# A change to a kernel

A Trainium2 kernel in raw Bass. Each change is traced through the code before it is run; then its result is given, and at the end why.

## The inputs

From the reference program:

~~~python
kernel_name = 'mk_sandwich_d1_jaxref_r4_6669b2'
~~~

The reference program's inputs, by name, type and shape:

~~~text
L0_attn_x: float32 [8, 512, 256]
L0_attn_w_q: float32 [256, 1024]
L0_attn_w_kv: float32 [256, 2048]
L0_attn_w_out: float32 [1024, 256]
L0_attn_b_out: float32 [256]
L0_attn_scale: float32 [1, 16, 1, 1]
L0_ffn_w1_w: float32 [1024, 256]
L0_ffn_w1_s: float32 [1024]
L0_ffn_w2_w: float32 [1024, 256]
L0_ffn_w2_s: float32 [1024]
L0_ffn_h1_w: float32 [1024, 1024]
L0_ffn_h1_s: float32 [1024]
L0_ffn_h2_w: float32 [1024, 1024]
L0_ffn_h2_s: float32 [1024]
L0_ffn_w3_w: float32 [256, 1024]
L0_ffn_w3_s: float32 [256]
~~~

## The kernel

This version passes the check below. Parts that the changes do not touch are left out, as marked.

~~~python
import concourse.bass as bass
from concourse import mybir
from contextlib import ExitStack
import numpy as np
B, S, D, H, DH = 8, 512, 256, 16, 64
HP = H // 2
NT = S // 128
HID = 1024
KH = HID // 128
EPS = 1e-5
TINY = 1e-24
TOP = 80.0
NG = B * H
NP = B * HP
NQ = B * 4
NU = 2 * NG
LAG = 3
SLOTS = NU + 13
FLAG_AT, BRANCH_AT = 237, NU - 1
f32, f32r, i32 = mybir.dt.float32, mybir.dt.float32r, mybir.dt.int32
ALU, ACT, AX = mybir.AluOpType, mybir.ActivationFunctionType, mybir.AxisListType
class Queue:
    def __init__(self, engine, sems):
        self.e, self.sems, self.seen = engine, sems, {}
    def wait_ge(self, name, value):
        if value > self.seen.get(name, 0):
            self.e.wait_ge(self.sems[name], value)
            self.seen[name] = value
class Semaphores(dict):
    def __init__(self, nc, ctx):
        super().__init__()
        self.nc, self.ctx = nc, ctx
    def __missing__(self, name):
        self[name] = self.ctx.enter_context(self.nc.semaphore("s_" + name))
        return self[name]
WPOS = {n: n + 1 for n in range(8)}
WOPOS = {k: k + 9 for k in range(4)}
WQ = {0: 2, 1: 4, 2: 6, 3: 8}
SPLITS = (9, 10, 13, 14)
WO_ALL = 12
def slot(i):
    g, c = divmod(i, 2)
    return g, c, g // H, i % 8, i < NU
def tiles_of(i):
    todo = {6: [(i // 8 + 2, 0)], 0: [(i // 8 + 1, 1)], 1: [(i // 8 + 1, 2)], 2: [(i // 8 + 1, 3)]}.get(i % 8, [])
    return [NT * Q + t for Q, t in todo if Q < NQ]
def values_of(i):
    Q = i // 8 + 1
    return 2 * Q + i % 8 - 3 if i % 8 in (3, 4) and Q < NQ else None
def pair_of(i):
    if i in (NU - 9, NU - 8):
        return NP - 1 if i == NU - 9 else None
    n = 2 * (i // 8) + {0: 1, 4: 2}.get(i % 8, NP)
    return n if n < NP else None
def taken_of(i):
    return {NU - 9: None, NU - 8: NP - 1}.get(i, pair_of(i))
def part_of(i):
    Q, r = (i - 17) // 8, i % 8
    return (Q, r - 1) if r in (1, 2) and 0 <= Q < NQ else None
def bank_plan():
    order = [(u, -2) for u in [("x", 0), ("x", 1), ("qk", NT - 1), ("v", 0), ("v", 1)]]
    order.append((("qk", NT), -1))
    for i in range(SLOTS):
        b = slot(i)[2]
        order += [(("qk", u), i) for u in tiles_of(i)]
        if values_of(i) is not None:
            order.append((("v", values_of(i)), i))
# ... lines 68 to 77 left out
    order += [(("x3", n), SLOTS + n) for n in range(2, 2 * B)]
    held = {"qk": 2.4, "v": 1.9, "Tk": 1.5, "Tq": 1.8, "x": 1.7, "y": 1.6, "flag": 1.5, "x3": 1}
    plan, last, free = {}, {}, {0: -3, 1: -3, 2: -3}
    for n, (user, i) in enumerate(order):
        bank = user[1] % 2 if user[0] == "x3" else min(free, key=free.get)
        plan[user] = bank, last.get(bank)
        last[bank], free[bank] = user, i + n / len(order) + (held[user[0]] if i >= 0 else 1 if user[0] == "qk" else 0)
    return plan
PLAN = bank_plan()
def qk_bank(M, u):
    return (M.FB[2], M.FB[3], M.OB[:, :])[u] if u < NT - 1 else M.G[PLAN["qk", u][0]][:, :]
def turn_bank(M, n, j):
    if n == 0 or n == 1 and j == 0:
        return M.OB[:, :] if n else M.FB[j]
    return M.G[PLAN["Tk" if j else "Tq", n][0]][:, :]
def copies(n, odd):
    return 16 * (n // 2 + (1 if n % 2 or odd else 0))
def wait_bank(q, user):
    bank, before = PLAN[user]
    if before is not None:
        kind, n = before
        if kind == "x":
            q.wait_ge("xh", n + 1)
            q.wait_ge("xl", n + 1)
        elif kind == "qk":
            q.wait_ge("qkn", n + 1)
        elif kind == "v":
            q.wait_ge("vh", 2 * (n + 1))
            q.wait_ge("vl", 2 * (n + 1))
        elif kind == "Tq":
            q.wait_ge("thq", n + 1)
            q.wait_ge("tlq", n + 1)
        elif kind == "Tk":
            q.wait_ge("thk", n + 1)
            q.wait_ge("tlk", n + 1)
        elif kind == "y":
            q.wait_ge("yb", n + 1)
        elif kind == "flag":
            q.wait_ge("flag", 1)
        elif kind == "x3":
            q.wait_ge("xh3", n - 1)
            q.wait_ge("xl3", n - 1)
    return bank
def free_quad(q, Q):
    q.wait_ge("v", 4 * (Q + 1))
    q.wait_ge("qk", NT * (Q + 1))
def free0(q):
    q.wait_ge("v", 4 * 4 * B)
    q.wait_ge("qk", NQ * NT)
def free1(q):
    free0(q)
    q.wait_ge("Tq", NP)
    q.wait_ge("Tk", NP)
def free2(q):
    q.wait_ge("pv", NU)
    q.wait_ge("ph", NU)
    q.wait_ge("pl", NU)
    q.wait_ge("ssum", NQ * NT)
def free3(q):
    q.wait_ge("out", 2 * NQ)
    q.wait_ge("on", 2 * NP)
    q.wait_ge("nl", NP)
PIECES = 22
F3, F4, F5 = 4, 12, 20
LOADS = (224, 225, 232, 233, 240, 241, 250, 253, 256, 257, 258, 259)
LOOKS = (16,) + tuple(32 * b + r for b in range(7) for r in (24, 27, 33))
COUNTS = (20,) + tuple(32 * b + r for b in range(7) for r in (26, 30, 38))
RAWS = tuple(8 * q + 1 for q in range(1, 28) if q == 4 or q % 4)
def invert_slot(n):
    return 4 * n + 8
def normal_slot(n):
    return 4 * n + 11
def low_slot(n):
    return normal_slot(n) + 1
def pairs(slot_of, i):
    return [n for n in range(NP) if slot_of(n) == i]
def grp(b, n, m):
    return 32 * b + (2 * m + 2 if n == 0 else 8 + 8 * n + m + 1)
def hcount(b, n, m):
    return 24 * b + 8 * n + m + 1
def last_bank(M, b, t):
    if b == B - 1:
        return (M.WB + M.TB)[t][:, 0:256]
    return M.WB[t // 2][:, (t % 2) * 256:(t % 2) * 256 + 256]
def wait_last(q, b, n):
    if n == 0:
        q.wait_ge("w3", NT * b)
    else:
        q.wait_ge("grp", grp(b, n - 1, KH - 1))
def sync_program(q, M):
    e, S = q.e, q.sems
    stage = M.stage
    def load_x(b):
        if b:
            q.wait_ge("xT", 2 * b)
        if b == B:
            q.wait_ge("x1", 16)
        for ts in (slice(0, 2), slice(2, 4)) if b == 0 else (slice(0, 4),):
            e.dma_start(M.xt[:, ts, :], M.x[b][:, ts, :] if b < B else M.x1[0]).then_inc(S["x0" if ts.stop == 2 else "x"], 16)
    def load_w(n):
        if n == 6:
            q.wait_ge("wh", WPOS[2])
            q.wait_ge("wl", WPOS[2])
        e.dma_start(stage[n], M.wqkv[:, n % 2, n // 2, :]).then_inc(S[f"wld{n}"], 16)
    def load_wo(k):
        if k >= 2:
            q.wait_ge("wh", WOPOS[k - 2])
            q.wait_ge("wl", WOPOS[k - 2])
        e.dma_start(M.ostage[k % 2], M.wout[:, 2 * k:2 * k + 2, :]).then_inc(S[f"wldo{k}"], 16)
    def stack(n, odd):
        g, own = 2 * n + odd, slice(64 * odd, 64 * odd + 64)
        to = M.stack[:, g % 3, :, :].bitcast(f32)
        for name in ("thk", "thq", "tlk", "tlq"):
            q.wait_ge(name, n + 1)
        if g >= 3:
            q.wait_ge("s", 2 * (g - 2))
        e.dma_start(to[0:64, :, :], M.turned[own, 1:4, :].bitcast(f32)).then_inc(S[f"k{n % 2}{odd}0"], 16)
        e.dma_start(to[64:128, 0:2, :], M.turned[own, 0:3:2, :].bitcast(f32)).then_inc(S[f"k{n % 2}{odd}1"], 16)
    def take_sums(g):
        n, odd = divmod(g, 2)
        row, to = slice(64 - odd, 65 - odd), slice(64 * odd, 64 * odd + 64)
        q.wait_ge("ev", g + 1)
        q.wait_ge("rp", n - 1)
        e.dma_start(M.Dp[to, n % 2, :], M.Ev[row, g % 4, :].rearrange("p (a b) -> p a b", b=8)
                    ).then_inc(S[f"dp{n % 2}{odd}"], 16)
    def store_rec(n):
        q.wait_ge("rp", n + 1)
        e.dma_start(M.rows[n], M.Rp[:, n % 2, :]).then_inc(S[f"rw{n % 2}"], 16)
    def spread_rec(n):
        q.wait_ge(f"rw{n % 2}", 16 * (n // 2 + 1))
        q.wait_ge("on", 2 * n)
        for odd in range(2):
            row = M.rows[n][64 * odd:64 * odd + 64, :].rearrange("a b -> (a b)").unsqueeze(0)
            e.dma_start(M.Rb[64 * odd:64 * odd + 64, :], row.to_broadcast([64, 512])
                        ).then_inc(S[f"rb{n % 2}{odd}"], 16)
    def load_xr(b):
        q.wait_ge("x1", 16 * b)
        q.wait_ge("cnt", min(3 * b + 4, PIECES))
        e.dma_start(M.xr[:, :, :], M.x[b]).then_inc(S["xr"], 16)
    def load_piece(n):
        (free2 if n < F5 else free3)(q)
        q.wait_ge("raw", 16 * PIECES)
        e.dma_start(M.place[n].bitcast(f32), M.raw[n]).then_inc(S[f"f{n}"], 16)
    def store_x1(b):
        q.wait_ge("x1r", NT * b + NT)
        e.dma_start(M.x1[b], M.xr[:, :, :]).then_inc(S["x1"], 16)
    def load_xv(b):
        if b >= 2:
            q.wait_ge(f"store{b % 2}", 16 * (b // 2))
        q.wait_ge("x1", 16 * (b + 1))
        free1(q)
        e.dma_start(M.xv[:, b % 2, :, :], M.x1[b]).then_inc(S[f"x1{b % 2}"], 16)
# ... lines 230 to 276 left out
def pool_program(q, M):
    e, S = q.e, q.sems
    e.memset(M.ident[:, :], 0.0).then_inc(S["c0"])
    e.memset(M.half[:, :], -0.5).then_inc(S["c0"])
    e.memset(M.ones[:, :], 1.0).then_inc(S["one"])
    for part, value in enumerate((1.0, 0.0)):
        e.memset(M.V[:, :, part, 64:65].bitcast(f32), value).then_inc(S["vc"])
    q.wait_ge("c0", 2)
    e.affine_select(out=M.ident[:, :], in_=M.ident[:, :], compare_op=ALU.not_equal, fill=1.0, base=0,
                    pattern=[[-1, 128]], channel_multiplier=1).then_inc(S["c1"])
    q.wait_ge("vc", 2)
    q.wait_ge("c1", 1)
    e.memset(M.stack[64:128, :, 2, :].bitcast(f32), 0.0).then_inc(S["tz"])
    q.wait_ge("tz", 1)
    def norm_root(b):
        q.wait_ge("ve", b + 1)
        e.tensor_tensor(M.rd[:, :], M.ve[:, :], M.half[:, 0:NT], ALU.pow).then_inc(S["rd"])
    def head_root(u):
        ss, rs, qd = M.ss[:, u % 4, :], M.rs[:, u % 4, :], (u // NT) % 4
        q.wait_ge("ssum", u + 1)
        e.tensor_scalar_max(ss, ss, TINY).then_inc(S["smax"])
        q.wait_ge("smax", u + 1)
        q.wait_ge("qkn", u - 3)
        e.tensor_tensor(rs, ss, M.half[:, 0:8], ALU.pow).then_inc(S["rs"])
        q.wait_ge("rs", u + 1)
        q.wait_ge("eq", 3)
        e.tensor_tensor(rs, rs, M.eq[:, qd, :, :, :].rearrange("p b c d -> p (b c d)"), ALU.mult).then_inc(S["rq"])
    def first_roots(u, pair):
        own = slice(4 * pair, 4 * pair + 4)
        ss, rs = M.ss[:, u:u + 2, own], M.rs[:, u:u + 2, own]
        if pair == 0:
            q.wait_ge("ssum", u + 2)
            e.tensor_scalar_max(M.ss[:, u:u + 2, :], M.ss[:, u:u + 2, :], TINY).then_inc(S["smax"], 2)
        q.wait_ge("smax", u + 2)
        e.tensor_tensor(rs, ss, M.half[:, 0:8].rearrange("p (a b) -> p a b", a=2), ALU.pow
                        ).then_inc(S["rs" if pair else "rsa"], 2)
        q.wait_ge("rs" if pair else "rsa", u + 2)
        q.wait_ge("eq", 3)
        for t in (u, u + 1):
            e.tensor_tensor(M.rs[:, t, own], M.rs[:, t, own], M.eq[:, 0, pair, :, :].rearrange("p c d -> p (c d)"),
                            ALU.mult).then_inc(S["rq" if pair else "rqa"])
    def o_high(n):
        q.wait_ge("on", 2 * n + 2)
        q.wait_ge("out", 2 * (n // 2))
        e.tensor_copy(M.nh[:, n % 2, :], M.on[:, :]).then_inc(S["nh"])
    def out_root(b):
        q.wait_ge("ve2", b + 1)
        e.tensor_tensor(M.rd2[:, :], M.ve2[:, :], M.half[:, 0:NT], ALU.pow).then_inc(S["rd2"])
    def ln1b(b, t):
        q.wait_ge("rd", b + 1)
        e.tensor_scalar(M.xt[:, t, :], M.xt[:, t, :], M.mv[:, t, 0:1], M.rd[:, t:t + 1],
                        ALU.subtract, ALU.mult).then_inc(S["xn"])
    def add_x(b, t):
        q.wait_ge("yn", NT * b + t + 1)
        q.wait_ge("xr", 16 * (b + 1))
        e.tensor_tensor(M.xr[:, t, :], M.xr[:, t, :], M.y[:, t, :], ALU.add).then_inc(S["x1r"])
    def norm_root3(b):
        q.wait_ge("ve3", b)
        e.tensor_tensor(M.rd[:, :], M.ve[:, :], M.half[:, 0:NT], ALU.pow).then_inc(S["rd3"])
    def out_root4(b):
        q.wait_ge("ve4", b + 1)
        e.tensor_tensor(M.rd2[:, :], M.ve2[:, :], M.half[:, 0:NT], ALU.pow).then_inc(S["rd4"])
    def last_root(t):
        q.wait_ge("ve4", B + t)
        e.tensor_tensor(M.rd2[:, t:t + 1], M.ve2[:, t:t + 1], M.half[:, 0:1], ALU.pow).then_inc(S["rd4"])
    def store(b):
        q.wait_ge("x2", NT * b + NT)
        e.dma_start(M.out[b], M.xv[:, b % 2, :, :]).then_inc(S[f"store{b % 2}"], 16)
    norm_root(0)
    for pair in range(2):
        first_roots(0, pair)
        first_roots(2, pair)
    head_root(NT)
    for i in range(SLOTS):
# ... lines 351 to 378 left out
                if n == 2 and b + 1 < B and m == 2:
                    norm_root3(b + 1)
    for t in range(NT):
        last_root(t)
    q.wait_ge(f"store{B % 2}", 16 * (B // 2))
    q.wait_ge(f"store{(B - 1) % 2}", 16 * (B // 2 - 1))
    q.wait_ge("last", 32)
def act_program(q, M):
    e, S = q.e, q.sems
    e.dma_start(M.bb[:, :], M.bout).then_inc(S["bb"], 16)
    e.dma_start(M.es[:, :], M.scale).then_inc(S["sc"], 16)
    q.wait_ge("sc", 16)
    e.activation(M.es[:, :], M.es[:, :], ACT.Exp).then_inc(S["es"])
    def x_high(b, k):
        bank = PLAN["x", 2 * b + k][0]
        q.wait_ge("xT", 2 * b + k + 1)
        q.wait_ge("v", 16 * b)
        e.activation(M.xh[:, k, :], M.G[bank][:, :], ACT.Copy).then_inc(S["xh"])
    def split_w(n):
        qd, k = divmod(n, 2)
        q.wait_ge(f"wld{n}", 16)
        e.activation(M.wh[:, qd, k, :], M.stage[n], ACT.Copy).then_inc(S["wh"])
    def split_wo(k):
        q.wait_ge(f"wldo{k}", 16)
        e.activation(M.oh[:, 2 * k:2 * k + 2, :], M.ostage[k % 2], ACT.Copy).then_inc(S["wh"])
    def square(u):
        q.wait_ge("qk", u + 1)
        q.wait_ge("ssum", u)
        e.activation(M.sq[:, :], qk_bank(M, u), ACT.Square).then_inc(S["sq"])
    def v_high(n):
        bank = PLAN["v", n][0]
        q.wait_ge("v", 2 * n + 2)
        q.wait_ge("pv", 8 * (n // 2 - 1))
        for src, hi, lo in M.v_move(bank, n):
            e.activation(hi, src, ACT.Copy).then_inc(S["vh"])
    def turn_high(n, j):
        q.wait_ge("Tk" if j else "Tq", n + 1)
        wait_stacked(q, n - 1)
        e.activation(M.turned[:, 1 if j else 2, :], turn_bank(M, n, j), ACT.Copy).then_inc(S["thk" if j else "thq"])
    def exp(i):
        q.wait_ge("s", i + 1)
        q.wait_ge("sh", 2)
        q.wait_ge("pl", i - 1)
        q.wait_ge("wl", WPOS[1])
        h = (i // 2) % H
        e.activation(M.P[:, i % 2, :], M.SB[i % 2][:, :], ACT.Exp, bias=M.sh[:, h:h + 1]).then_inc(S["exp"])
    def p_high(u):
        q.wait_ge("exp", u + 1)
        q.wait_ge("pv", u - 3)
        e.activation(M.Ph[:, u % 4, :], M.P[:, u % 2, :], ACT.Copy).then_inc(S["ph"])
    def evacuate(g):
        q.wait_ge("pv", 2 * g + 2)
        q.wait_ge("on", 2 * (g // 2 - 1))
        q.wait_ge("wl", WPOS[6])
        e.activation(M.Ev[:, g % 4, :], M.OB[:, :], ACT.Copy).then_inc(S["ev"])
    def copy_piece(n):
        raw, src = M.raw[n], M.pieces[n]
        e.dma_start(raw, src).then_inc(S["raw"], 16)
    def load_piece(n):
        free_quad(q, NQ - 4 + n // 3)
        q.wait_ge("raw", 16 * PIECES)
        e.dma_start(M.place[n].bitcast(f32), M.raw[n]).then_inc(S[f"f{n}"], 16)
    def look_piece(n):
        q.wait_ge("wh", WO_ALL)
        q.wait_ge("wl", WO_ALL)
        q.wait_ge("x1", 16 * (max(n - 1, 0) // 3))
        q.wait_ge("cnt", n)
        e.dma_start(M.flat_look, M.pieces[n].rearrange("p a b -> p (a b)")).then_inc(S["look"], 16)
    def x3_high(b):
        for k in range(2):
            bank = PLAN["x3", 2 * b + k][0]
            q.wait_ge("xT3", 2 * b + k - 1)
            q.wait_ge("grp", grp(b - 1, 0, KH - 1))
            e.activation(M.xh3[:, k, :], M.TB[bank][:, :], ACT.Copy).then_inc(S["xh3"])
    def gate(b, n, m):
        u = m % 2
        q.wait_ge("grp", grp(b, n, m))
        q.wait_ge("cst", 64)
        if n == 0:
            q.wait_ge("ed", 8 * b + m - 1)
            free1(q)
            e.activation(M.gg[:, u, :], M.FB[(2 * m) % 4][:, :], ACT.Silu,
                         scale=M.sc["s1"][:, m:m + 1]).then_inc(S["ea"])
        else:
            q.wait_ge("hl", hcount(b, n, m) - 2)
            e.activation(M.hr[:, u, :], M.FB[m % 4][:, :], ACT.Gelu,
                         scale=M.sc["t1" if n == 1 else "t2"][:, m:m + 1]).then_inc(S["ea"])
    def high0(b, m):
        q.wait_ge("ed", 8 * b + m + 1)
        q.wait_ge("w3", NT * b)
        (free3 if b % 2 else free2)(q)
        e.activation(M.hh[b % 2][:, m, :], M.hr[:, m % 2, :], ACT.Copy).then_inc(S["hh0"])
    split_w(0)
    split_w(1)
    x_high(0, 0)
    x_high(0, 1)
    square(0)
    square(1)
    split_w(2)
    square(2)
    square(3)
    split_w(3)
    v_high(0)
    v_high(1)
    turn_high(0, 1)
    turn_high(0, 0)
    square(NT)
    for i in range(SLOTS):
        g, c, b, r, live = slot(i)
        if b < B and i % 32 == 22:
            x_high(b + 1, 0)
            x_high(b + 1, 1)
        if i == 1:
            turn_high(1, 1)
            turn_high(1, 0)
        if live:
            exp(i)
            p_high(i)
        if i % 2 == 0 and 0 <= i // 2 - 2 < NG:
            evacuate(i // 2 - 2)
        if i < 4:
            split_w(4 + i)
        if i in SPLITS:
            split_wo(SPLITS.index(i))
        for u in tiles_of(i):
            square(u)
        if values_of(i) is not None:
            v_high(values_of(i))
        if i and taken_of(i) is not None:
            turn_high(taken_of(i), 1)
# ... lines 509 to 532 left out
def wait_stacked(q, n):
    if n == 0:
        q.wait_ge("s", 2)
    if n >= 0:
        for odd in range(2):
            for part in range(2):
                q.wait_ge(f"k{n % 2}{odd}{part}", copies(n, odd))
def vector_program(q, M):
    e, S = q.e, q.sems
    def scales():
        e.memset(M.eq[:, :, :, :, :].rearrange("p a b c d -> p (a b c d)"), 1.0).then_inc(S["eq"])
        q.wait_ge("es", 1)
        for j in range(2):
            q.wait_ge("eq", 1)
            e.tensor_copy(M.eq[:, :, j, 0, :], M.es[:, :].rearrange("p (a b d) -> p a b d", a=4, b=2)[:, :, j, :]
                          ).then_inc(S["eq"])
        e.tensor_scalar(M.sh[:, :], M.es[:, :], -1.0, TOP, ALU.mult, ALU.add).then_inc(S["sh"])
        q.wait_ge("sh", 1)
        e.tensor_scalar_min(M.sh[:, :], M.sh[:, :], 0.0).then_inc(S["sh"])
    def stats(src, t, st, mv, name, n):
        e.bn_stats(st[:, t, :], src).then_inc(S[name + "a"])
        q.wait_ge(name + "a", n)
        e.bn_aggr(mv[:, t, :], st[:, t, :]).then_inc(S[name + "b"])
    def ln1(b, t):
        q.wait_ge("x0" if b == 0 and t < 2 else "x", 16 * (b + 1))
        q.wait_ge("xn", NT * b)
        stats(M.xt[:, t, :], t, M.st, M.mv, "ln1", NT * b + t + 1)
        if t == NT - 1:
            q.wait_ge("ln1b", NT * b + NT)
            e.tensor_scalar_add(M.ve[:, :], M.mv[:, :, 1], EPS).then_inc(S["ve"])
    def ln1b(b, t):
        q.wait_ge("rd", b + 1)
        e.tensor_scalar(M.xt[:, t, :], M.xt[:, t, :], M.mv[:, t, 0:1], M.rd[:, t:t + 1],
                        ALU.subtract, ALU.mult).then_inc(S["xn"])
    def x_low(b, k):
        bank = PLAN["x", 2 * b + k][0]
        q.wait_ge("xh", 2 * b + k + 1)
        q.wait_ge("v", 16 * b)
        e.tensor_tensor(M.xl[:, k, :], M.G[bank][:, :], M.xh[:, k, :].bitcast(f32), ALU.subtract).then_inc(S["xl"])
    def split_w(n):
        qd, k = divmod(n, 2)
        q.wait_ge("wh", WPOS[n])
        e.tensor_tensor(M.wl[:, qd, k, :], M.stage[n], M.wh[:, qd, k, :].bitcast(f32),
                        ALU.subtract).then_inc(S["wl"])
    def split_wo(k):
        o = slice(2 * k, 2 * k + 2)
        q.wait_ge("wh", WOPOS[k])
        e.tensor_tensor(M.ol[:, o, :], M.ostage[k % 2], M.oh[:, o, :].bitcast(f32), ALU.subtract).then_inc(S["wl"])
    def head_sums(u):
        q.wait_ge("sq", u + 1)
        q.wait_ge("rs", u - 3)
        e.reduce_sum(M.ss[:, u % 4, :], M.sq[:, :].rearrange("p (h d) -> p h d", d=DH), AX.X).then_inc(S["ssum"])
    def head_scale(u):
        Q, t = divmod(u, NT)
        r = M.rs[:, u % 4, :].unsqueeze(2).to_broadcast([128, 8, DH])
        q.wait_ge("rq", u + 1)
        q.wait_ge("Tq", 2 * Q - 2)
        q.wait_ge("Tk", 2 * Q - 2)
        e.tensor_tensor(M.qk[:, Q % 2, t, :].rearrange("p (h d) -> p h d", d=DH),
                        qk_bank(M, u).rearrange("p (h d) -> p h d", d=DH), r, ALU.mult).then_inc(S["qkn"])
    def first_scale(t, pair):
        cols = slice(256 * pair, 256 * pair + 256)
        r = M.rs[:, t, 4 * pair:4 * pair + 4].unsqueeze(2).to_broadcast([128, 4, DH])
        q.wait_ge("rq" if pair else "rqa", t + 1)
        e.tensor_tensor(M.qk[:, 0, t, cols].rearrange("p (h d) -> p h d", d=DH),
                        qk_bank(M, t)[:, cols].rearrange("p (h d) -> p h d", d=DH), r, ALU.mult
                        ).then_inc(S["qkn" if pair else "qkna"])
    def v_low(n):
        bank = PLAN["v", n][0]
        q.wait_ge("vh", 2 * n + 2)
        q.wait_ge("pv", 8 * (n // 2 - 1))
        for src, hi, lo in M.v_move(bank, n):
            e.tensor_tensor(lo, src, hi.bitcast(f32), ALU.subtract).then_inc(S["vl"])
    def turn_low(n, j):
        q.wait_ge("thk" if j else "thq", n + 1)
        wait_stacked(q, n - 1)
        high, low = (1, 0) if j else (2, 3)
        e.tensor_tensor(M.turned[:, low, :], turn_bank(M, n, j), M.turned[:, high, :].bitcast(f32), ALU.subtract
                        ).then_inc(S["tlk" if j else "tlq"])
    def p_low(u):
        q.wait_ge("ph", u + 1)
        q.wait_ge("pv", u - 3)
        e.tensor_tensor(M.Pl[:, u % 4, :], M.P[:, u % 2, :], M.Ph[:, u % 4, :].bitcast(f32),
                        ALU.subtract).then_inc(S["pl"])
    def invert(n):
        for odd in range(2):
            q.wait_ge(f"dp{n % 2}{odd}", 16 * (n // 2 + 1))
        if n >= 2:
            q.wait_ge(f"rw{n % 2}", 16 * (n // 2))
        e.reciprocal(M.Rp[:, n % 2, :], M.Dp[:, n % 2, :]).then_inc(S["rp"])
    def normal(n):
        q.wait_ge("nl", n)
        for odd in range(2):
            own = slice(64 * odd, 64 * odd + 64)
            q.wait_ge(f"rb{n % 2}{odd}", 16 * (n // 2 + 1))
            q.wait_ge("ev", 2 * n + odd + 1)
            e.tensor_tensor(M.on[own, :], M.Ev[own, (2 * n + odd) % 4, :], M.Rb[own, :],
                            ALU.mult).then_inc(S["on"])
    def o_low(n):
        q.wait_ge("nh", n + 1)
        q.wait_ge("out", 2 * (n // 2))
        e.tensor_tensor(M.nl[:, n % 2, :], M.on[:, :], M.nh[:, n % 2, :].bitcast(f32),
                        ALU.subtract).then_inc(S["nl"])
    def add_part(Q, half):
        n = 2 * Q + half
        y = M.y[:, 2 * half:2 * half + 2, :]
        q.wait_ge("out", n + 1)
        if Q % 4 == 0:
            q.wait_ge("bb", 16)
            q.wait_ge("wl", WPOS[7])
            if Q:
                q.wait_ge("x1r", NT * (Q // 4 - 1) + 2 * half + 2)
        q.wait_ge("yb", n - 1)
        e.tensor_tensor(y, M.G[PLAN["y", n][0]][:, :].rearrange("p (a b) -> p a b", a=2),
                        y if Q % 4 else M.bb[:, :].unsqueeze(1).to_broadcast([128, 2, 256]), ALU.add).then_inc(S["yb"])
    def finish(b, t):
        q.wait_ge("yb", 8 * b + 7 + t // 2)
        stats(M.y[:, t, :], t, M.st2, M.mv2, "ln2", NT * b + t + 1)
        if t == NT - 1:
            q.wait_ge("ln2b", NT * b + NT)
            e.tensor_scalar_add(M.ve2[:, :], M.mv2[:, :, 1], EPS).then_inc(S["ve2"])
    def out_scale(b, t):
        q.wait_ge("rd2", b + 1)
        e.tensor_scalar(M.y[:, t, :], M.y[:, t, :], M.mv2[:, t, 0:1], M.rd2[:, t:t + 1],
                        ALU.subtract, ALU.mult).then_inc(S["yn"])
    def finish2(b, t):
        out_scale(b, t)
        q.wait_ge("yn", NT * b + t + 1)
        q.wait_ge("xr", 16 * (b + 1))
        e.tensor_tensor(M.xr[:, t, :], M.xr[:, t, :], M.y[:, t, :], ALU.add).then_inc(S["x1r"])
    def count_piece(n):
        q.wait_ge("look", 16 * (n + 1))
        words = M.flat_look.bitcast(mybir.dt.uint16)
        e.tensor_scalar(words[:, 0:2048:2], words[:, 0:2048:2], 0.0, None, ALU.not_equal, ALU.add,
                        accum_out=M.cnt[:, n:n + 1]).then_inc(S["cnt"])
    def count_all():
        q.wait_ge("cnt", PIECES)
        e.reduce_sum(M.tot[:, :], M.cnt[:, :], AX.X).then_inc(S["tot"])
    def flag():
        q.wait_ge("fsum", 1)
        e.tensor_copy(M.flag[:, :], M.G[PLAN["flag", 0][0]][:, 0:1]).then_inc(S["flag"])
    def norm3(b, t):
        q.wait_ge(f"x1{b % 2}", 16 * (b // 2 + 1))
        q.wait_ge("xn", NT * (B + 1))
        q.wait_ge("xn3", NT * (b - 1))
        stats(M.xv[:, b % 2, t, :], t, M.st, M.mv, "ln3", NT * (b - 1) + t + 1)
        if t == NT - 1:
            q.wait_ge("ln3b", NT * b)
            e.tensor_scalar_add(M.ve[:, :], M.mv[:, :, 1], EPS).then_inc(S["ve3"])
    def norm3b(b, t):
        q.wait_ge("rd3", b)
        q.wait_ge("xT", 2 * B + 2)
        q.wait_ge("xT3", 2 * (b - 1))
        e.tensor_scalar(M.xn[:, t, :], M.xv[:, b % 2, t, :], M.mv[:, t, 0:1], M.rd[:, t:t + 1],
                        ALU.subtract, ALU.mult).then_inc(S["xn3"])
    def x3_low(b):
        for k in range(2):
            bank = PLAN["x3", 2 * b + k][0]
            q.wait_ge("xh3", 2 * b + k - 1)
            e.tensor_tensor(M.xl3[:, k, :], M.TB[bank][:, :], M.xh3[:, k, :].bitcast(f32),
                            ALU.subtract).then_inc(S["xl3"])
    def gate(b, m):
        u = m % 2
        q.wait_ge("grp", grp(b, 0, m))
        q.wait_ge("ea", hcount(b, 0, m))
        q.wait_ge("hl", hcount(b, 0, m) - 2)
        e.scalar_tensor_tensor(out=M.hr[:, u, :], in0=M.FB[(2 * m + 1) % 4][:, :], scalar=M.sc["s2"][:, m:m + 1],
                               in1=M.gg[:, u, :], op0=ALU.mult, op1=ALU.mult).then_inc(S["ed"])
    def halves(b, n, m):
# ... lines 702 to 708 left out
            (free3 if dst else free2)(q)
            e.tensor_copy(hi, raw).then_inc(S["hh"])
            q.wait_ge("hh", 16 * b + 8 * (n - 1) + m + 1)
        wait_last(q, b, n)
        (free3 if dst else free2)(q)
        e.tensor_tensor(lo, raw, hi.bitcast(f32), ALU.subtract).then_inc(S["hl"])
    def finish4(b, t):
        q.wait_ge("w3", NT * b + (t + 1 if b == B - 1 else NT))
        q.wait_ge("s3", 16)
        q.wait_ge("x2", NT * b)
        free3(q)
        e.tensor_tensor(M.yf[:, t, :], last_bank(M, b, t), M.s3b[:, :], ALU.mult).then_inc(S["wy"])
        q.wait_ge("wy", NT * b + t + 1)
        stats(M.yf[:, t, :], t, M.st2, M.mv2, "ln4", NT * b + t + 1)
        if b == B - 1:
            q.wait_ge("ln4b", NT * b + t + 1)
            e.tensor_scalar_add(M.ve2[:, t:t + 1], M.mv2[:, t, 1:2], EPS).then_inc(S["ve4"])
        elif t == NT - 1:
            q.wait_ge("ln4b", NT * b + NT)
            e.tensor_scalar_add(M.ve2[:, :], M.mv2[:, :, 1], EPS).then_inc(S["ve4"])
    def finish4b(b, t):
        q.wait_ge(f"x1{b % 2}", 16 * (b // 2 + 1))
        q.wait_ge("rd4", b + 1 + (t if b == B - 1 else 0))
        e.tensor_scalar(M.yf[:, t, :], M.yf[:, t, :], M.mv2[:, t, 0:1], M.rd2[:, t:t + 1],
                        ALU.subtract, ALU.mult).then_inc(S["yn4"])
        q.wait_ge("yn4", NT * b + t + 1)
        e.tensor_tensor(M.xv[:, b % 2, t, :], M.xv[:, b % 2, t, :], M.yf[:, t, :], ALU.add).then_inc(S["x2"])
    for t in range(NT):
        ln1(0, t)
    split_w(0)
    for t in range(NT):
        ln1b(0, t)
    split_w(1)
    x_low(0, 0)
    x_low(0, 1)
    scales()
    head_sums(0)
    head_sums(1)
    split_w(2)
    head_sums(2)
    head_sums(3)
    first_scale(0, 0)
    first_scale(1, 0)
    split_w(3)
    first_scale(2, 0)
    first_scale(3, 0)
    v_low(0)
    turn_low(0, 1)
    turn_low(0, 0)
    v_low(1)
    head_sums(NT)
    for t in range(NT):
        first_scale(t, 1)
    head_scale(NT)
    for i in range(NU + 1):
        g, c, b, r, live = slot(i)
        i32_, pb, n = i % 32, i // 32 - 1, i // 4 + 1
        if b < B and i32_ == 22:
            x_low(b + 1, 0)
            x_low(b + 1, 1)
        if 0 <= i - 1 < NU:
            p_low(i - 1)
        if i and part_of(i - 1) is not None and i < BRANCH_AT:
            add_part(*part_of(i - 1))
        if i and taken_of(i - 1) is not None:
            turn_low(taken_of(i - 1), 1)
            turn_low(taken_of(i - 1), 0)
        for u in tiles_of(i - 1) if i else []:
            head_sums(u)
        if i and values_of(i - 1) is not None:
            v_low(values_of(i - 1))
        for n in pairs(invert_slot, i):
            invert(n)
        for u in tiles_of(i - 2) if i > 1 else []:
            head_scale(u)
        for n in pairs(low_slot, i):
# ... lines 785 to 787 left out
        if i < 4:
            split_w(4 + i)
        if i in SPLITS:
            split_wo(SPLITS.index(i))
# ... lines 792 to 838 left out
                    else:
                        finish4b(b - 1, m - NT)
                if n == 2 and b + 1 < B:
                    if m in (1, 2):
                        norm3(b + 1, 2 * m - 2)
                        norm3(b + 1, 2 * m - 1)
                    if m in (4, 5):
                        norm3b(b + 1, 2 * m - 8)
                        norm3b(b + 1, 2 * m - 7)
        if b + 1 < B:
            x3_low(b + 1)
    finish4(B - 1, 0)
    for t in range(1, NT):
        finish4(B - 1, t)
        finish4b(B - 1, t - 1)
    finish4b(B - 1, NT - 1)
def tensor_program(q, M):
    e, S = q.e, q.sems
    def turn_idle(n):
        q.wait_ge("c1", 1)
        for _ in range(n):
            e.transpose(M.FB[0][:, 0:128], M.ident[:, :], M.ident[:, :])
    def x_turn(b, k):
        bank = wait_bank(q, ("x", 2 * b + k))
        q.wait_ge("c1", 1)
        for t in range(NT):
            q.wait_ge("xn", NT * b + t + 1)
            d = e.transpose(M.G[bank][:, t * 128:(t + 1) * 128], M.xt[:, t, k * 128:(k + 1) * 128], M.ident[:, :])
        d.then_inc(S["xT"])
    def project(t, qd, c0, c1, ps):
        xs = slice(t * 128, (t + 1) * 128)
        for k in range(2):
            todo = ((M.xh, M.wh), (M.xl, M.wh), (M.xh, M.wl))
            for n, (l, r) in enumerate(todo):
                d = e.matmul(ps, l[:, k, xs], r[:, qd, k, c0:c1], start=k == 0 and n == 0, stop=k == 1 and n == 2,
                             skip_group_check=True)
        return d
    def qk_tile(u):
        b, qd, t = u // (4 * NT), u // NT % 4, u % NT
        if u >= NT - 1:
            wait_bank(q, ("qk", u))
        q.wait_ge("xh", 2 * b + 2)
        q.wait_ge("xl", 2 * b + 2)
        q.wait_ge("wh", WQ[qd])
        q.wait_ge("wl", WQ[qd])
        project(t, qd, 0, 512, qk_bank(M, u)).then_inc(S["qk"])
    def v_tiles(n):
        b, qd, half = n // 8, n // 2 % 4, n % 2
        bank = wait_bank(q, ("v", n))
        q.wait_ge("xh", 2 * b + 2)
        q.wait_ge("xl", 2 * b + 2)
        for t in (2 * half, 2 * half + 1):
            o = (t % 2) * 256
            project(t, qd, 512, 768, M.G[bank][:, o:o + 256]).then_inc(S["v"])
    def turn(n, j):
        if n > 1 or n and j:
            wait_bank(q, ("Tk" if j else "Tq", n))
        elif n:
            q.wait_ge("qkn", NT - 1)
        to, o = turn_bank(M, n, j), (n % 2) * 256 + j * 128
        for t in range(NT):
            q.wait_ge("qkn" if n else "qkna", NT * (n // 2) + t + 1)
            d = e.transpose(to[:, t * 128:(t + 1) * 128], M.qk[:, (n // 2) % 2, t, o:o + 128],
                            M.ident[:, :])
        d.then_inc(S["Tk" if j else "Tq"])
    def scores(i):
        g, c = divmod(i, 2)
        n, k = g // 2, g % 3
        if g == 0:
            for name in ("thk", "thq", "tlk", "tlq"):
                q.wait_ge(name, 1)
            q.wait_ge("qkn", 2 * i)
            for j in range(2):
                ps, own = M.SB[i][:, j * 512:j * 512 + 512], slice((2 * c + j) * 128, (2 * c + j + 1) * 128)
                e.matmul(ps, M.turned[0:64, 1, own], M.turned[0:64, 2, :], start=True, stop=False)
                e.matmul(ps, M.turned[0:64, 0, own], M.turned[0:64, 2, :], start=False, stop=False)
                d = e.matmul(ps, M.turned[0:64, 1, own], M.turned[0:64, 3, :], start=False, stop=True)
            d.then_inc(S["s"])
            return
# ... lines 918 to 921 left out
        for j in range(2):
            ps = M.SB[i % 2][:, j * 512:j * 512 + 512]
            key = M.stack[:, k, 0, (2 * c + j) * 128:(2 * c + j + 1) * 128]
            e.matmul(ps, key, M.stack[:, k, 1, :], start=True, stop=False)
            d = e.matmul(ps, key, M.stack[:, k, 2, :], start=False, stop=True)
        d.then_inc(S["s"])
    def values(u):
        g, c = divmod(u, 2)
        Q = g // 4
# ... lines 931 to 938 left out
        for j in range(2):
            jt = 2 * c + j
            both, low = M.v_operands(Q, jt, g % 4)
            for m, (v, p) in enumerate(((both, M.Ph), (both, M.Pl), (low, M.Ph))):
                d = e.matmul(M.OB[:, :], v, p[:, u % 4, j * 512:(j + 1) * 512], start=jt == 0 and m == 0,
                             stop=jt == 3 and m == 2)
        d.then_inc(S["pv"])
    def outp(Q, half):
        bank = wait_bank(q, ("y", 2 * Q + half))
        q.wait_ge("nl", 2 * Q + 2)
        q.wait_ge("wh", WO_ALL)
        q.wait_ge("wl", WO_ALL)
        for t in (2 * half, 2 * half + 1):
            ts = slice(t * 128, (t + 1) * 128)
            ps = M.G[bank][:, (t % 2) * 256:(t % 2) * 256 + 256]
            for p in range(2):
                for m, (l, r) in enumerate(((M.nh, M.oh), (M.nl, M.oh), (M.nh, M.ol))):
                    d = e.matmul(ps, l[:, p, ts], r[:, 2 * (Q % 4) + p, :], start=p == 0 and m == 0,
                                 stop=p == 1 and m == 2, skip_group_check=True)
        d.then_inc(S["out"])
    def turn3(b):
        for k in range(2):
            bank = wait_bank(q, ("x3", 2 * b + k))
            q.wait_ge("xn3", NT * b)
            for t in range(NT):
                d = e.transpose(M.TB[bank][:, t * 128:(t + 1) * 128], M.xn[:, t, k * 128:(k + 1) * 128],
                                M.ident[:, :])
            d.then_inc(S["xT3"])
    def wait_group(b, n, m):
# ... lines 968 to 982 left out
        if n == 0 and m == 0:
            q.wait_ge("xl3" if b else "xl", 2 * (b if b else B + 1))
    def flag_sum():
        bank = wait_bank(q, ("flag", 0))
        q.wait_ge("tot", 1)
        q.wait_ge("one", 1)
        e.matmul(M.G[bank][:, 0:1], M.ones[:, :], M.tot[:, :], start=True, stop=True).then_inc(S["fsum"])
    def kind(rounded):
        return f32r if rounded else f32
    def group(b, n, m, rounded):
        ms, to = slice(m * 128, (m + 1) * 128), kind(rounded)
        wait_group(b, n, m)
        if n == 0:
            for j, f in enumerate((M.f1, M.f2)):
                ps = M.FB[(2 * m + j) % 4][:, :]
                for k in range(2):
                    q.wait_ge(f"f{2 * j + k}", 16)
                    w = f[:, k, ms].bitcast(to)
                    e.matmul(ps, w, M.xh3[:, k, :].bitcast(to), start=k == 0, stop=False)
                    d = e.matmul(ps, w, M.xl3[:, k, :].bitcast(to), start=False, stop=k == 1)
                d.then_inc(S["grp"])
            return
        f, src = (M.f3, M.f4)[n - 1], (b + n - 1) % 2
        ps = M.FB[m % 4][:, :]
        for k in range(KH):
            q.wait_ge(f"f{(F3, F4)[n - 1] + k}", 16)
            q.wait_ge("hl", hcount(b, n - 1, k))
            w = f[:, k, ms].bitcast(to)
            e.matmul(ps, w, M.hh[src][:, k, :].bitcast(to), start=k == 0, stop=False)
            d = e.matmul(ps, w, M.hl[src][:, k, :].bitcast(to), start=False, stop=k == KH - 1)
        d.then_inc(S["grp"])
    def last_tiles(b, rounded):
        src, to = b % 2, kind(rounded)
        for t in range(NT):
            ts = slice(t * 128, (t + 1) * 128)
            ps = last_bank(M, b, t)
            for k in range(KH):
                q.wait_ge("hl", hcount(b, 2, k))
# ... lines 1021 to 1025 left out
                w = M.f5[:, k, :].bitcast(to)
                e.matmul(ps, M.hh[src][:, k, ts].bitcast(to), w, start=k == 0, stop=False)
                d = e.matmul(ps, M.hl[src][:, k, ts].bitcast(to), w, start=False, stop=k == KH - 1)
            d.then_inc(S["w3"])
    def layers(b, rounded):
        for n in range(3):
            for m in range(KH):
                group(b, n, m, rounded)
                if b == 0 and n < 2 and m == 1:
                    outp(NQ - 2 + n, 0)
                    outp(NQ - 2 + n, 1)
        if b + 1 < B:
            turn3(b + 1)
        last_tiles(b, rounded)
    def attention(i):
        if 0 <= i - LAG < NU:
            values(i - LAG)
        for u in tiles_of(i):
            qk_tile(u)
        if values_of(i) is not None:
            v_tiles(values_of(i))
        if pair_of(i) is not None:
            turn(pair_of(i), 1)
            turn(pair_of(i), 0)
        if part_of(i) is not None and i < BRANCH_AT:
            outp(*part_of(i))
        if i < NU and i % 32 == 21:
            x_turn(i // 32 + 1, 0)
            x_turn(i // 32 + 1, 1)
        if i == FLAG_AT:
            flag_sum()
    def rest(rounded):
        for i in range(BRANCH_AT, NU + LAG):
            attention(i)
        for b in range(B):
            layers(b, rounded)
    q.wait_ge("x0", 16)
    turn_idle(20)
    x_turn(0, 0)
    x_turn(0, 1)
    turn_idle(6)
    for t in range(NT):
        qk_tile(t)
    v_tiles(0)
    v_tiles(1)
    turn(0, 1)
    turn(0, 0)
    qk_tile(NT)
    for i in range(NU):
        scores(i)
        if i < BRANCH_AT:
            attention(i)
    q.wait_ge("flag", 1)
    word = e.value_load(M.flag[0:1, 0:1].bitcast(i32))
    seen = dict(q.seen)
    with e.If(word != 0):
        rest(False)
    q.seen = dict(seen)
    with e.Else():
        rest(True)
    q.seen = seen
class Memory:
    def v_move(self, bank, n):
        first = 8 * (n // 2 % 2) + 4 * (n % 2)
        hi, lo = (self.V[:, first:first + 4, part, :] for part in range(2))
        src = self.G[bank][:, :].rearrange("p (a b d) -> p a b d", a=4, b=2)
        return [(src[:, :, odd, :], hi[:, :, 65 * odd:65 * odd + 64], lo[:, :, 65 * odd:65 * odd + 64])
                for odd in range(2)]
    def v_operands(self, Q, jt, k):
        at, odd = 8 * (Q % 2) + 2 * jt + k // 2, k % 2
        return self.V[:, at, 0, odd:odd + 128], self.V[:, at, 1, odd:odd + 128]
def attention_memory(M, sb):
    w = sb("w", [128, 4, 2, 2, 768], f32r)
    M.wh, M.wl = w[:, :, 0, :, :], w[:, :, 1, :, :]
    M.qk = sb("qk", [128, 2, NT, 512], f32)
    M.sq = sb("sq", [128, 512], f32)
    M.V = sb("V", [128, 2 * NT * 2, 2, 129], f32r)
    M.turned = sb("turned", [128, 4, 512], f32r)
    M.stack = sb("stack", [128, 3, 3, 512], f32r)
    M.P = sb("P", [128, 2, 1024], f32)
    M.Ph = sb("Ph", [128, 4, 1024], f32r)
    M.Pl = sb("Pl", [128, 4, 1024], f32r)
    work = sb("work", [128, 6, 512], f32)
    M.Ev, M.Rb, M.on = work[:, 0:4, :], work[:, 4, :], work[:, 5, :]
    M.nh = sb("nh", [128, 2, 512], f32r)
    M.nl = sb("nl", [128, 2, 512], f32r)
    M.oh = sb("oh", [128, HP, 256], f32r)
    M.ol = sb("ol", [128, HP, 256], f32r)
    M.y = sb("y", [128, NT, 256], f32)
    M.xr = sb("xr", [128, NT, 256], f32)
    M.bb = sb("bb", [128, 256], f32)
    M.es = sb("es", [128, H], f32)
    M.sh = sb("sh", [128, H], f32)
    M.eq = sb("eq", [128, 4, 2, 2, 2], f32)
    M.ss = sb("ss", [128, 4, 8], f32)
    M.rs = sb("rs", [128, 4, 8], f32)
    M.Dp = sb("Dp", [128, 2, 8], f32)
    M.Rp = sb("Rp", [128, 2, 8], f32)
    flat = work[:, :, :].rearrange("p a b -> p (a b)")
    M.stage = ([M.P[:, i, 0:768] for i in range(2)] + [flat[:, i * 768:(i + 1) * 768] for i in (0, 1, 2, 3, 0)]
               + [M.y[:, :, :].rearrange("p a b -> p (a b)")[:, 0:768]])
    M.flat_look = M.xr[:, :, :].rearrange("p a b -> p (a b)")
    M.ostage = [M.xr[:, 0:2, :], M.xr[:, 2:4, :]]
def feed_forward_memory(M, sb):
    M.f1 = sb("f1", [128, 2, HID], f32r)
    M.f2 = sb("f2", [128, 2, HID], f32r)
    M.f3 = sb("f3", [128, KH, HID], f32r)
    M.xv = sb("xv", [128, 2, NT, D], f32)
    M.gg = sb("gg", [128, 2, 512], f32)
    M.hr = sb("hr", [128, 2, 512], f32)
    hh0 = sb("hh0", [128, KH, 512], f32r)
    hl0 = sb("hl0", [128, KH, 512], f32r)
    M.f4 = sb("f4", [128, KH, HID], f32r)
    hh1 = sb("hh1", [128, KH, 512], f32r)
    hl1 = sb("hl1", [128, KH, 512], f32r)
    M.f5 = sb("f5", [128, KH, D], f32r)
    M.yf = sb("yf", [128, NT, D], f32)
    M.s3b = sb("s3b", [128, D], f32)
    M.hh, M.hl = (hh0, hh1), (hl0, hl1)
def build(nc, x, wqkv, wout, bout, scale, w1, w2, h1, h2, w3, s1, s2, t1, t2, s3, out):
    M = Memory()
    M.x, M.wqkv, M.wout, M.bout, M.scale, M.s3, M.out = x, wqkv, wout, bout, scale, s3, out
    M.rows = nc.dram_tensor("rows", (NP, 128, 8), f32, kind="Internal").ap()
    M.x1 = nc.dram_tensor("x1", (B, 128, NT, 256), f32, kind="Internal").ap()
    raw = [nc.dram_tensor(name, s, f32, kind="Internal").ap() for name, s in (
        ("raw1", (128, 2, HID)), ("raw2", (128, 2, HID)), ("raw3", (128, KH, HID)), ("raw4", (128, KH, HID)),
        ("raw5", (128, KH, D)))]
    with ExitStack() as ctx:
        sems = Semaphores(nc, ctx)
        def on(stack):
            return lambda name, shape, dt: stack.enter_context(nc.sbuf_tensor(name, shape, dt))
        M.SB = [ctx.enter_context(nc.psum_tensor(f"pair{i}", [128, 1024], f32)) for i in range(2)]
        M.G = [ctx.enter_context(nc.psum_tensor(f"bank{i}", [128, 512], f32)) for i in range(3)]
        M.OB = ctx.enter_context(nc.psum_tensor("bank3", [128, 512], f32))
        M.FB = [M.SB[i][:, j * 512:j * 512 + 512] for i in range(2) for j in range(2)]
        M.TB, M.WB = M.G[0:2], [M.G[2], M.OB]
        sb = on(ctx)
        M.ident, M.half = sb("ident", [128, 128], f32), sb("half", [128, 8], f32)
        M.cnt, M.tot = sb("cnt", [128, PIECES], f32), sb("tot", [128, 1], f32)
        M.ones = sb("ones", [128, 128], f32)
        M.flag, M.pre = sb("flag", [128, 1], f32), sb("pre", [128, 1], f32)
        M.sc = {n: sb("c" + n, [128, KH], f32) for n in ("s1", "s2", "t1", "t2")}
        M.constants = [(n, M.sc[n][:, :], a) for n, a in (("s1", s1), ("s2", s2), ("t1", t1), ("t2", t2))]
        M.st, M.mv = sb("st3", [128, NT, 6], f32), sb("mv3", [128, NT, 2], f32)
        M.ve, M.rd = sb("ve3", [128, NT], f32), sb("rd3", [128, NT], f32)
        M.st2, M.mv2 = sb("st4", [128, NT, 6], f32), sb("mv4", [128, NT, 2], f32)
        M.ve2, M.rd2 = sb("ve4", [128, NT], f32), sb("rd4", [128, NT], f32)
        M.xt, M.xh, M.xl = sb("xt", [128, NT, 256], f32), sb("xh", [128, 2, 512], f32r), sb("xl", [128, 2, 512], f32r)
        M.xn, M.xh3, M.xl3 = M.xt, M.xh, M.xl
        with ExitStack() as a:
            attention_memory(M, on(a))
        with ExitStack() as a:
            feed_forward_memory(M, on(a))
        M.pieces, M.raw, M.place = [], [], []
        for w, r, f in zip((w1, w2, h1, h2, w3), raw, (M.f1, M.f2, M.f3, M.f4, M.f5)):
            step = 1024 // w.shape[2]
            for k in range(0, w.shape[1], step):
                ks = slice(k, k + step)
                M.pieces.append(w[:, ks, :])
                M.raw.append(r[:, ks, :])
# ... lines 1186 to 1188 left out
            def _(e):
                sync_program(Queue(e, sems), M)
            @block.gpsimd
            def _(e):
                pool_program(Queue(e, sems), M)
            @block.scalar
            def _(e):
                act_program(Queue(e, sems), M)
            @block.vector
            def _(e):
                vector_program(Queue(e, sems), M)
            @block.tensor
            def _(e):
                tensor_program(Queue(e, sems), M)
def kernel(**inputs):
    import concourse.bacc as bacc
    from concourse.bass_utils import run_bass_kernel_spmd as run
    def c(a):
        return np.ascontiguousarray(a)
    g = {k.replace("L0_", ""): np.asarray(v) for k, v in inputs.items()}
    wq = g["attn_w_q"].reshape(D, 4, 2, 128)
    wk = g["attn_w_kv"][:, :H * DH].reshape(D, 4, 2, 128)
    wv = g["attn_w_kv"][:, H * DH:].reshape(D, 4, 256)
    qk = np.stack([wq, wk], axis=3).reshape(D, 4, 512)
    wqkv = np.concatenate([qk, wv], axis=2).reshape(2, 128, 4, 768).transpose(1, 0, 2, 3)
    def rows(w):
        return c(w.reshape(-1, 128, w.shape[1]).transpose(1, 0, 2))
    def cols(v):
        return c(v.reshape(-1, 128).T)
    arrays = {
# ... lines 1219 to 1224 left out
        "h1": rows(g["ffn_h1_w"].T), "h2": rows(g["ffn_h2_w"].T), "w3": rows(g["ffn_w3_w"].T),
        "s1": cols(g["ffn_w1_s"]), "s2": cols(g["ffn_w2_s"]),
        "t1": cols(g["ffn_h1_s"]), "t2": cols(g["ffn_h2_s"]),
        "s3": c(np.broadcast_to(g["ffn_w3_s"], (128, D))),
    }
    nc = bacc.Bacc("TRN2", target_bir_lowering=False, num_devices=1)
    args = [nc.dram_tensor("in_" + k, a.shape, mybir.dt.from_np(a.dtype), kind="ExternalInput").ap()
            for k, a in arrays.items()]
    o = nc.dram_tensor("out_0", (B, 128, NT, D), mybir.dt.float32, kind="ExternalOutput").ap()
# ... lines 1234 to 1238 left out
~~~

## The check

Each version is built for the chip and then run in the instruction-level simulator with its race detector on. The run must end, and the outputs must be finite and agree with the reference within bounds. A version can fail by a data race, a semaphore race, a deadlock, NaN or inf, wrong values, a read of memory that it has not written, or a refusal by the build. The simulator fills memory that was never written with NaN and refuses most reads of bytes that still belong to an earlier tile.

## Change 1, to the kernel above

~~~diff
--- before.py
+++ after.py
@@ -304,10 +304,9 @@
     def first_roots(u, pair):
         own = slice(4 * pair, 4 * pair + 4)
         ss, rs = M.ss[:, u:u + 2, own], M.rs[:, u:u + 2, own]
-        if pair == 0:
-            q.wait_ge("ssum", u + 2)
-            e.tensor_scalar_max(M.ss[:, u:u + 2, :], M.ss[:, u:u + 2, :], TINY).then_inc(S["smax"], 2)
-        q.wait_ge("smax", u + 2)
+        q.wait_ge("ssum" if pair else "ssuma", u + 2)
+        e.tensor_scalar_max(ss, ss, TINY).then_inc(S["smax" if pair else "smaxa"], 2)
+        q.wait_ge("smax" if pair else "smaxa", u + 2)
         e.tensor_tensor(rs, ss, M.half[:, 0:8].rearrange("p (a b) -> p a b", a=2), ALU.pow
                         ).then_inc(S["rs" if pair else "rsa"], 2)
         q.wait_ge("rs" if pair else "rsa", u + 2)
@@ -405,6 +404,14 @@
         q.wait_ge("qk", u + 1)
         q.wait_ge("ssum", u)
         e.activation(M.sq[:, :], qk_bank(M, u), ACT.Square).then_inc(S["sq"])
+    def first_square(u, pair):
+        half, cols = slice(256 * (u % 2), 256 * (u % 2) + 256), slice(256 * pair, 256 * pair + 256)
+        q.wait_ge("qk" if pair else "qka", u + 1)
+        if u < 2:
+            q.wait_ge("ssuma", (u + 3) * pair)
+        else:
+            q.wait_ge("ssum" if pair else "ssuma", u - 1)
+        e.activation(M.sq[:, half], qk_bank(M, u)[:, cols], ACT.Square).then_inc(S["sq" if pair else "sqa"])
     def v_high(n):
         bank = PLAN["v", n][0]
         q.wait_ge("v", 2 * n + 2)
@@ -472,11 +479,11 @@
     split_w(1)
     x_high(0, 0)
     x_high(0, 1)
-    square(0)
-    square(1)
+    for t in range(NT):
+        first_square(t, 0)
     split_w(2)
-    square(2)
-    square(3)
+    for t in range(NT):
+        first_square(t, 1)
     split_w(3)
     v_high(0)
     v_high(1)
@@ -574,6 +581,11 @@
         q.wait_ge("wh", WPOS[n])
         e.tensor_tensor(M.wl[:, qd, k, :], M.stage[n], M.wh[:, qd, k, :].bitcast(f32),
                         ALU.subtract).then_inc(S["wl"])
+    def first_split(n, rest):
+        cols = slice(256, 768) if rest else slice(0, 256)
+        q.wait_ge("wh", WPOS[n])
+        e.tensor_tensor(M.wl[:, 0, n, cols], M.stage[n][:, cols], M.wh[:, 0, n, cols].bitcast(f32),
+                        ALU.subtract).then_inc(S["wl" if rest else "wla"])
     def split_wo(k):
         o = slice(2 * k, 2 * k + 2)
         q.wait_ge("wh", WOPOS[k])
@@ -582,6 +594,11 @@
         q.wait_ge("sq", u + 1)
         q.wait_ge("rs", u - 3)
         e.reduce_sum(M.ss[:, u % 4, :], M.sq[:, :].rearrange("p (h d) -> p h d", d=DH), AX.X).then_inc(S["ssum"])
+    def first_sums(u, pair):
+        half, own = slice(256 * (u % 2), 256 * (u % 2) + 256), slice(4 * pair, 4 * pair + 4)
+        q.wait_ge("sq" if pair else "sqa", u + 1)
+        e.reduce_sum(M.ss[:, u, own], M.sq[:, half].rearrange("p (h d) -> p h d", d=DH), AX.X
+                     ).then_inc(S["ssum" if pair else "ssuma"])
     def head_scale(u):
         Q, t = divmod(u, NT)
         r = M.rs[:, u % 4, :].unsqueeze(2).to_broadcast([128, 8, DH])
@@ -594,6 +611,7 @@
         cols = slice(256 * pair, 256 * pair + 256)
         r = M.rs[:, t, 4 * pair:4 * pair + 4].unsqueeze(2).to_broadcast([128, 4, DH])
         q.wait_ge("rq" if pair else "rqa", t + 1)
+        q.wait_ge("sq", t + 1)
         e.tensor_tensor(M.qk[:, 0, t, cols].rearrange("p (h d) -> p h d", d=DH),
                         qk_bank(M, t)[:, cols].rearrange("p (h d) -> p h d", d=DH), r, ALU.mult
                         ).then_inc(S["qkn" if pair else "qkna"])
@@ -735,23 +753,27 @@
         e.tensor_tensor(M.xv[:, b % 2, t, :], M.xv[:, b % 2, t, :], M.yf[:, t, :], ALU.add).then_inc(S["x2"])
     for t in range(NT):
         ln1(0, t)
-    split_w(0)
     for t in range(NT):
         ln1b(0, t)
-    split_w(1)
+    first_split(0, 0)
+    first_split(1, 0)
     x_low(0, 0)
     x_low(0, 1)
+    first_split(0, 1)
+    first_sums(0, 0)
+    first_split(1, 1)
+    first_sums(1, 0)
     scales()
-    head_sums(0)
-    head_sums(1)
-    split_w(2)
-    head_sums(2)
-    head_sums(3)
+    first_sums(2, 0)
+    first_sums(3, 0)
+    for t in range(NT):
+        first_sums(t, 1)
     first_scale(0, 0)
     first_scale(1, 0)
-    split_w(3)
+    split_w(2)
     first_scale(2, 0)
     first_scale(3, 0)
+    split_w(3)
     v_low(0)
     turn_low(0, 1)
     turn_low(0, 0)
@@ -865,6 +887,12 @@
             q.wait_ge("xn", NT * b + t + 1)
             d = e.transpose(M.G[bank][:, t * 128:(t + 1) * 128], M.xt[:, t, k * 128:(k + 1) * 128], M.ident[:, :])
         d.then_inc(S["xT"])
+    def project_half(t, k, c0, c1, ps):
+        xs = slice(t * 128, (t + 1) * 128)
+        for n, (l, r) in enumerate(((M.xh, M.wh), (M.xl, M.wh), (M.xh, M.wl))):
+            d = e.matmul(ps, l[:, k, xs], r[:, 0, k, c0:c1], start=k == 0 and n == 0, stop=k == 1 and n == 2,
+                         skip_group_check=True)
+        return d
     def project(t, qd, c0, c1, ps):
         xs = slice(t * 128, (t + 1) * 128)
         for k in range(2):
@@ -875,13 +903,29 @@
         return d
     def qk_tile(u):
         b, qd, t = u // (4 * NT), u // NT % 4, u % NT
-        if u >= NT - 1:
+        if u >= NT:
             wait_bank(q, ("qk", u))
         q.wait_ge("xh", 2 * b + 2)
         q.wait_ge("xl", 2 * b + 2)
         q.wait_ge("wh", WQ[qd])
         q.wait_ge("wl", WQ[qd])
-        project(t, qd, 0, 512, qk_bank(M, u)).then_inc(S["qk"])
+        if u < NT:
+            q.wait_ge("sqa", u + 1)
+        c0 = 0 if u >= NT else 256
+        project(t, qd, c0, 512, qk_bank(M, u)[:, c0:512]).then_inc(S["qk"])
+    def first_tiles(u):
+        for t in (u, u + 1):
+            if t == NT - 1:
+                wait_bank(q, ("qk", t))
+        for k in range(2):
+            q.wait_ge("xh", k + 1)
+            q.wait_ge("xl", k + 1)
+            q.wait_ge("wh", WPOS[k])
+            q.wait_ge("wla", k + 1)
+            for t in (u, u + 1):
+                d = project_half(t, k, 0, 256, qk_bank(M, t)[:, 0:256])
+                if k:
+                    d.then_inc(S["qka"])
     def v_tiles(n):
         b, qd, half = n // 8, n // 2 % 4, n % 2
         bank = wait_bank(q, ("v", n))
@@ -1064,6 +1108,8 @@
     x_turn(0, 0)
     x_turn(0, 1)
     turn_idle(6)
+    first_tiles(0)
+    first_tiles(2)
     for t in range(NT):
         qk_tile(t)
     v_tiles(0)
~~~

### Trace

1. The diff, hunk by hunk.
- Pool `first_roots`: the clamp of `ss` goes from one full-width op to one per pair. Semaphores `ssuma`/`ssum` and `smaxa`/`smax`.
- ACT: new `first_square`, reading half a qk bank into half of `M.sq`, with `qka`/`qk`, `ssuma`/`ssum`, `sqa`/`sq`. The prologue replaces `square(0..3)`.
- DVE: new `first_split` (columns 0:256 signal `wla`, 256:768 signal `wl`), new `first_sums`, an extra `sq` wait in `first_scale`, and a reordered prologue.
- PE: new `project_half` and `first_tiles`. `qk_tile(u<4)` now writes only columns 256:512, after a wait on `sqa`. `wait_bank` for tile 3 moves into `first_tiles`.

2. Pool counts. DVE `first_sums(t,0)` raises `ssuma` to 4 and `first_sums(t,1)` raises `ssum` to 4. Pool runs (0,0): `ssuma`>=2, `smaxa`=2, `rsa`=2, `rqa`=2. (2,0) waits for 4 and brings each to 4. (0,1) waits `ssum`>=2 and sets `smax`=2; (2,1) gives `smax`=4. `head_root(4)` adds one and waits `smax`>=5, which matches the old total of 4 before it. `M.ss[:, 0:2, 0:4]` is clamped in place while DVE may write `ss[:,0,4:8]` or `ss[:,2,:]`. Are any bytes shared? Pair 0 takes floats 0..3 and 8..11 of a partition; `first_sums(0,1)` writes 4..7 and `first_sums(2,0)` writes 16..19. They are disjoint. The pow reads the same `own` slice after `smaxa` or `smax`.

3. Reuse of `M.sq`. Tile u uses half u%2.
- Pair 0: u=0,1 wait 0 on a fresh buffer. u=2 waits `ssuma`>=1, so `first_sums(0,0)` has read half 0. u=3 waits 2.
- Pair 1: u=0 waits `(0+3)*1`=3, so `first_sums(2,0)` has finished with half 0. u=1 waits 4. u=2 waits `ssum`>=1, u=3 waits 2.
- `square(4)` overwrites all 512 columns after `q.wait_ge("ssum", u)` with 4, when every pair-1 sum is done; the pair-0 sums precede them on a queue the Trainium skill gives as strict FIFO.
Each read follows `sqa` or `sq` at u+1. No overwrite is too early.

4. PE writes and the bank plan. Tiles 0, 1, 2 use `FB[2]`, `FB[3]` and `OB`. Does tile 3 still get a safe bank? Running `bank_plan` on its first users: x0 takes bank 0, x1 bank 1, qk3 bank 2 with no predecessor, v0 bank 0, v1 bank 1, qk4 bank 0 after v0. These orders lie in the printed prefix, so the omitted later ones do not alter them. `if t == NT - 1: wait_bank(...)` is called and has nothing to wait for; `u >= NT` keeps it for tile 4, which waits `vh`>=2 and `vl`>=2.

5. Accumulation bits. In `first_tiles(0)` the issue order is k=0 tile 0, k=0 tile 1, k=1 tile 0, k=1 tile 1. The tiles occupy separate banks, so one's `start` clears nothing of the other's. `start=k == 0 and n == 0` occurs once per tile, and six products accumulate. Later `qk_tile(0)` starts columns 256:512 in the same bank: the Trainium skill's PSUM page says that `first_mm` clears bits over the whole bank but leaves data alone. The first half's six products are already complete in program order, and nothing adds to columns 0:256 afterwards, so the cleared bits do no harm.

6. Bank collisions, where PE, ACT and DVE share each qk bank.
- PE second half against ACT's pair-0 read: `q.wait_ge("sqa", u + 1)` orders PE after that read.
- ACT's pair-1 read: `qk`>=u+1 puts it after PE's second half.
- DVE `first_scale(t,0)`: `rqa` alone would allow it beside PE's second half or ACT's pair-1 square. The new `q.wait_ge("sq", t + 1)` follows `first_square(t,1)`, which itself followed PE. Both are closed.
- ACT pair 0 against PE's first half: `qka`>=u+1 comes from the final k=1 matmul of that tile.
- Later writers: `scores(1)` waits `qkn`>=2 before `SB[1]`; `turn(1,0)` waits `qkn`>=3 before `OB`. `qkn` counts pair-1 scales, which follow all squares and pair-0 scales of the tile.

7. Operand readiness for `first_tiles`. For k it reads `xh[:,k]`, `xl[:,k]`, `wh[:,0,k,0:256]` and `wl[:,0,k,0:256]`. Waits are `xh`, `xl` at k+1, `wh` at `WPOS[k]`=k+1 and `wla` at k+1; `first_split(k,0)` writes exactly those `wl` columns. `qk_tile(0)` reads `wl` columns 256:512 after `wl`>=2, written by `first_split(0,1)` and `(1,1)`. `v_tiles` takes 512:768, also from these. Nothing is read unwritten.

8. Other users of `wl`. Its count is 1, 2 from the two rest splits, then 3, 4 from `split_w(2)`, `split_w(3)`, so `WPOS` stays true. `exp` waits `wl`>=2 before reusing `M.P`, the storage of stages 0 and 1. Are the column 0:256 reads done? Both `first_split(*,0)` come before both rest splits on DVE, so yes. `load_w(6)` reuses stage 2 after `wh`, `wl`>=3, which is `split_w(2)`, moved later but still third.

9. Could the new order hang? DVE's first cross point is `first_sums(0,0)`, needing `sqa`>=1. ACT does that after `x_high(0,1)` and PE's `qka`>=1, which needs `wla`>=2 and `xl`>=2; both were issued earlier on DVE. DVE then does `first_split(1,1)`, so `wl` is 2, `first_sums(1,0)` and `scales` (needs only `es`, early on ACT). Tiles 2 and 3: `first_square(2,0)` needs `qka`>=3 and `ssuma`>=1, both available. PE `qk_tile(3)` needs `sqa`>=4, and `first_square(3,0)` needs `ssuma`>=2. All progress.

10. Pair 1: ACT runs `split_w(2)`, then `first_square(0,1)` with `qk`>=1 and `ssuma`>=3; DVE's `first_sums(0,1)` feeds `ssum` for tile 2. Pool has `eq`>=3 by then, so `rqa` arrives for `first_scale(0,0)`. DVE's `split_w(2)` needs `wh`>=3, issued on ACT before the pair-1 squares; `split_w(3)` needs `wh`>=4, whose ACT instruction follows only squares already satisfied. PE's `turn(0,*)` waits `qkna`, with no reverse dependency. `head_sums(4)` needs `sq`>=5: `square(4)` needs `qk`>=5, hence `vh`, `vl`>=2, `wh` and `wl`>=4, all issued before `head_sums(4)`. ACT's `turn_high` needs `Tk`/`Tq`, available after the pair-0 scales. No cycle appears.

11. Operand shapes: `first_sums` reduces [128,4,64] to [128,4]; the square is 256 to 256 columns; `first_split` slices the 768-column stage in step with `wl`. DVE arithmetic takes at most one PSUM input. No new SBUF is allocated. Five semaphore names are added; their total cannot be fully formed because `sync_program` and others are partly omitted.

12. Weighing: no fault was found. The riskiest new access is PE writing the second half of a qk bank whose first half ACT and DVE read. It is closed by `q.wait_ge("sqa", u + 1)` on PE and `q.wait_ge("sq", t + 1)` in `first_scale`. The forecast is a pass.

Verdict before the run: it passes the check (chance of passing: 93 in 100).

### Result

The version passed the check. It also gave the right result on a Trainium2 chip.

## Why change 1 passed

A near version failed with a data race:

~~~text
PsumBankConflict: PSUM bank conflict (core 0): PE WRITE(pair1) and the earlier Activation READ(pair1) both use PSUM bank 3, partitions 0-31, and nothing orders them: the earlier instruction is Activation instruction #9 and engine PE is only synchronized with Activation instructions through #8.
Prior Instruction I-2724 : ACT Activation wait:S[s_qka]>=2 out=[dt.float32@sq_set+256:[[512, 128], [1, 256]]] in=[dt.float32@pair1_set+512:[[1024, 128], [1, 256]], 0, 1, 0] func=ActivationFunctionType.Square  update:S[s_sqa]++1
[cut]
~~~

From that version to this one:

~~~diff
--- before.py
+++ after.py
@@ -612,4 +612,5 @@
         r = M.rs[:, t, 4 * pair:4 * pair + 4].unsqueeze(2).to_broadcast([128, 4, DH])
         q.wait_ge("rq" if pair else "rqa", t + 1)
+        q.wait_ge("sq", t + 1)
         e.tensor_tensor(M.qk[:, 0, t, cols].rearrange("p (h d) -> p h d", d=DH),
                         qk_bank(M, t)[:, cols].rearrange("p (h d) -> p h d", d=DH), r, ALU.mult
@@ -909,4 +910,6 @@
         q.wait_ge("wh", WQ[qd])
         q.wait_ge("wl", WQ[qd])
+        if u < NT:
+            q.wait_ge("sqa", u + 1)
         c0 = 0 if u >= NT else 256
         project(t, qd, c0, 512, qk_bank(M, u)[:, c0:512]).then_inc(S["qk"])
~~~

The easiest place to break is PE's second-half write. `qk_tile(t)` writes columns 256:512 of a PSUM bank while ACT's `first_square(t, 0)` may still be reading columns 0:256. The columns differ, but the Trainium skill's PSUM page makes the hazard one of bank and quadrant, not address.

In this version `q.wait_ge("sqa", u + 1)` holds PE until that read is complete. The near version lacks this line, and its message names that pair: an Activation Square with `wait:S[s_qka]>=2` (tile 1, the upper half of `pair1`) against a PE write in bank 3.

PE was synchronized through Activation #8 but not #9. The printed order agrees: `qk_tile` waits `wl` at 2, which comes from `first_split(1, 1)`. On DVE that follows `first_sums(0, 0)`, which waits `sqa` at 1. Tile 0's square was therefore likely covered indirectly, and tile 1's was not.

The near diff also adds `q.wait_ge("sq", t + 1)` in `first_scale`. In the printed prologue it emits no wait: `first_sums(3, 1)` has already waited `sq` at 4, so `seen` suppresses it.

The code before change 1 projected all 512 columns in one `project` before `square` ran, so no write of that tile's own projection followed the read.

The trace in hindsight. Step 6 decided it, with the `sqa` wait on PE.

Step 6 is false where it says "`rqa` alone would allow it beside PE's second half or ACT's pair-1 square", and step 12 repeats this by naming the `sq` line as a closer. All four `first_sums(t, 1)` precede `first_scale(0, 0)` on DVE, so `sq` at 4 has already been waited for.

Step 9 is false in "DVE's first cross point is `first_sums(0,0)`": `ln1b` waits `rd` from Pool and `x_low` waits `xh` from ACT earlier. No cycle follows from either.

Step 11's semaphore total rests partly on left-out lines. The pass settles that doubt and the deadlock doubt of steps 9 and 10 for this version.

To carry over. When a PSUM tile's projection is split into column halves so that another engine reads one half early, check that the PE write of the other half waits for that read, tile by tile, because disjoint columns of one bank and quadrant still collide.
